# A change to a kernel

A Trainium2 kernel in raw Bass. Each change is traced through the code before it is run; then its result is given, and at the end why.

## The inputs

From the reference program:

~~~python
kernel_name = 'mk_metaformer_d1_conv_nchw256_r4_5e6be4'
~~~

The reference program's inputs, by name, type and shape:

~~~text
x: float32 [8, 64, 16, 16]
L0_conv_w_qkv: float32 [192, 64]
L0_conv_w_dw: float32 [192, 1, 5, 5]
L0_conv_w_pw: float32 [24, 8, 8]
L0_conv_w_proj: float32 [64, 128]
L0_conv_bn_gamma: float32 [64]
L0_conv_bn_beta: float32 [64]
L0_conv_bn_mean: float32 [64]
L0_conv_bn_var: float32 [64]
L0_ffn_Wg: float32 [64, 8]
L0_ffn_bg: float32 [8]
L0_ffn_W1: float32 [8, 64, 256]
L0_ffn_b1: float32 [8, 256]
L0_ffn_W2: float32 [8, 256, 64]
L0_ffn_b2: float32 [8, 64]
~~~

## The kernel

This version passes the check below. Parts that the changes do not touch are left out, as marked.

~~~python
from contextlib import ExitStack
import concourse.bass as bass
from concourse import mybir
import numpy as np
F32 = mybir.dt.float32
F32R = mybir.dt.float32r
ALU = mybir.AluOpType
ACT = mybir.ActivationFunctionType
AX = mybir.AxisListType
B, C, H, W = 8, 64, 16, 16
N = H * W
G, I = 24, 8
# ... lines 13 to 15 left out
HEADS = 16
HD = HEADS * I
HH = HD // 2
KW = HH + 1
NW = HD + HEADS
E, HID, KC = 8, 256, 2
PAIRS = B // 2
# ... lines 23 to 28 left out
C_PAR = C_HEAD + HEADS
# ... lines 30 to 51 left out
def build(nc, x, w_qkv, w_dw, w_pw, w_proj, vectors, wg, w1, b1, w2, b2, consts, select, out):
    ctx = ExitStack()
    with ctx:
        def sb(name, shape, dt=F32):
            return ctx.enter_context(nc.sbuf_tensor(name, shape, dt))
        def sem(name):
            return ctx.enter_context(nc.semaphore(name))
        X = sb("X", [128, 4 * N])
        CEN = sb("CEN", [128, 128])
        IDT = sb("IDT", [128, 128])
        CST = sb("CST", [128, C_END])
# ... lines 63 to 69 left out
        VEC = sb("VEC", [128, 4 * C + E])
        WG = sb("WG", [128, E])
        W1 = sb("W1", [128, E * HID])
        B1 = sb("B1", [128, E * KC])
# ... lines 74 to 80 stand in the diff
        WPS = sb("WPS", [128, 2, C])
        WPM = sb("WPM", [128, 1])
        WGS = sb("WGS", [128, 2, E], F32R)
        WT = sb("WT", [2 * OF_PART * E, PARTS, N])
# ... lines 85 to 96 left out
        MS = sb("MS", [128, 16, 3 * HD])
        MSQ = sb("MSQ", [128, PAIRS, 3, 8, BLOCK, I])
        HEADWISE = sb("HEADWISE", [128, 3 * 2 * 640 + 2 * 4 * 512])
        QP = HEADWISE[:, 0:3840].rearrange("p (q g s j t) -> p q g s j t", q=3, g=2, s=PAIRS, j=5)
        CV = HEADWISE[:, 3840:].rearrange("p (n r t) -> p n r t", n=2, r=4)
        XB = sb("XB", [128, 2, 16, C])
        XBM = sb("XBM", [128, 16])
        SQ2 = sb("SQ2", [128, 2, TILES, C + 1])
        KR = sb("KR", [128, PAIRS, 4, HD])
        VM = sb("VM", [128, PAIRS, 2, 4, 2, KW])
# ... lines 107 to 127 left out
        ATT = late(2, TILES, HD)
# ... lines 129 to 136 left out
                else hidden_more[:, slot - IN_MS, :]
        WH = W1[:, 0:2 * PT].rearrange("p (k t) -> p k t", k=2)
        outs = XP[:, :].rearrange("p (s n) -> p s n", s=PAIRS)
        PAR = CST[:, C_PAR:C_PAR + 2]
# ... lines 141 to 153 stand in the diff
        TOKEN_BANK = 5
        GATE_BANKS = 1, 4
        QUAD = 4
        WEIGHTED, ADDED_BY_POOL = 6, 4
        x_in, dw_in = [sem("x_in_0"), sem("x_in_1")], sem("dw_in")
        cst_in, sel_in, pw_in, wq_in = sem("cst_in"), sem("sel_in"), sem("pw_in"), sem("wq_in")
        ones_made, ident_made, centre_made = sem("ones_made"), sem("ident_made"), sem("centre_made")
        vec_in, w1_in, w2_in = sem("vec_in"), sem("w1_in"), sem("w2_in")
        b1_in, b2_in, wp_in = sem("b1_in"), sem("b2_in"), sem("wp_in")
        warm_set = sem("warm_set")
        pads_set = sem("pads_set")
        pwq_made, zeros_set = sem("pwq_made"), sem("zeros_set")
        rs_ready, rs_copied = sem("rs_ready"), sem("rs_copied")
        tokens_up, stats_done = sem("tokens_up"), sem("stats_done")
        wqc_ready, wqc_copied = sem("wqc_ready"), sem("wqc_copied")
        xp_v, xp_s, xp_p = sem("xp_v"), sem("xp_s"), sem("xp_p")
        var_ready, dev1_ready, r1_ready = sem("var_ready"), sem("dev1_ready"), sem("r1_ready")
        qkv_ready, scaled_v, scaled_s = sem("qkv_ready"), sem("scaled_v"), sem("scaled_s")
# ... lines 172 to 182 stand in the diff
        a_filled, a_read = ([sem(f"a_{k}{s}") for s in range(PAIRS)] for k in ("filled", "read"))
        b_filled, b_read = ([sem(f"b_{k}{s}") for s in range(PAIRS)] for k in ("filled", "read"))
        A_KV, A_NUM, A_ATTT, A_XT = 1, 2, 3, 4
        B_QT, B_NUM, B_PROJ = 1, 2, 3
        gate_ready, gate_read = sem("gate_ready"), sem("gate_read")
        gap_ready, exp_ready, wdn_ready = sem("gap_ready"), sem("exp_ready"), sem("wdn_ready")
        turned, wt_read, tokens_read, wt_out = sem("turned"), sem("wt_read"), sem("tokens_read"), sem("wt_out")
        wb_in = [[sem(f"wb_in_{slot}{ep}") for ep in range(E // 2)] for slot in range(2)]
        h_ready, gelu_done, w2_done, y_read = sem("h_ready"), sem("gelu_done"), sem("w2_done"), sem("y_read")
        out_ready, stored, added = sem("out_ready"), sem("stored"), sem("added")
        wh_in, weighted, biased = sem("wh_in"), sem("weighted"), sem("biased")
        v_chain = sem("v_chain")
        def in_token_order(k, first, last):
            pixels = slice(first, last)
            return (XP[:, 512 * k:512 * k + 512].rearrange("p (r q t) -> p r q t", q=4, r=4)[:, pixels],
                    X[:, 512 * k:512 * k + 512].rearrange("p (t q r) -> p r q t", q=4, r=4)[:, pixels])
        def pixel(j, rows):
            return XP[rows, 128 * j:128 * j + 128]
        def qkv_heads(j, h):
            pair, xr = divmod(j, 4)
            return (MSQ[:, 2 * h + pair, :, :, (xr + 2) % 4, :].rearrange("p q h i -> p h q i"),
                    PS[:, QKV_BANKS[j // 2][h], QKV * (j % 2):QKV * (j % 2) + QKV]
# ... lines 205 to 211 left out
        def second_half(s, kind):
            return PS[:, BACK_BANKS[s], :].rearrange("p (x k c) -> p k x c", k=2, x=4)[:, kind]
        def second_of_q(s, part):
            return (MS[:, 4 * s:4 * s + 4, HH:HD],
                    PS[:, BACK_Q_BANKS[s], :].rearrange("p (x k c) -> p k x c", k=2, x=4)[:, part])
        def head_columns(n, g):
            return PS[:, TURNED_BANKS[n][g], :].rearrange("p (s t) -> p s t", s=PAIRS)
        def blocks(n, g, first):
            return QP[:, 2 - n, g, :, first:first + 4, :].rearrange("p s j t -> p s (j t)")
        def masked_v(s, b):
            return (VM[:, s, 0, :, b, 0:HH].rearrange("p x (h i) -> p x h i", h=8), first_half(s, 2), PAR[:, b:b + 1])
# ... lines 223 to 225 left out
        def band_factors(q, g):
            return (BANDS[:, DY * (2 * q + g):DY * (2 * q + g) + DY, :]
                    .rearrange("p d (x o) -> p d x o", o=I),
                    RS[:, :, 3 * DY * g + DY * q:3 * DY * g + DY * q + DY].rearrange("p x d -> p d x").unsqueeze(3)
# ... lines 230 to 234 left out
        def _(sp):
            sp.dma_start(X[:, 0:2 * N], x[:, 0:2 * N]).then_inc(x_in[0], 16)
            sp.dma_start(X[:, 2 * N:4 * N], x[:, 2 * N:4 * N]).then_inc(x_in[1], 16)
            for h in range(2):
                sp.dma_start(WQ[C * h:C * h + C, :], w_qkv).then_inc(wq_in, 16)
            sp.dma_start(PW[:, :, :].rearrange("p g o -> p (g o)"),
                         w_pw.unsqueeze(0).broadcast_to([W, I, QKV])).then_inc(pw_in, 16)
            sp.dma_start(CST[:, :], consts).then_inc(cst_in, 16)
            sp.dma_start(VEC[:, :], vectors.unsqueeze(0).broadcast_to([128, 4 * C + E])).then_inc(vec_in, 16)
# ... lines 244 to 267 left out
            def spread_over_hidden():
                sp.wait_ge(w_low, 3)
                for k in range(2):
                    sp.dma_start(WH[:, k, :].rearrange("p (b n) -> p b n", b=2),
                                 spread[PAIRS - 1].rearrange("(b e) n -> e b n", b=2)[WEIGHTED + k].unsqueeze(0)
                                 .broadcast_to([128, 2, N])).then_inc(wh_in, 16)
# ... lines 274 to 289 left out
        def _(pool):
            pool.memset(WARM[:, :], 0.0).then_inc(warm_set, 1)
            pool.memset(IDT[:, :], 1.0).then_inc(ones_made, 1)
            pool.wait_ge(ones_made, 1)
            pool.affine_select(out=IDT[:, :], in_=IDT[:, :], pattern=[[1, 128]], compare_op=ALU.is_equal, fill=0.0,
# ... lines 295 to 314 left out
            pool.tensor_copy(VM[:, :, :, :, :, HH].rearrange("p s h r b -> p (s h r) b"),
                             PAR.unsqueeze(1).broadcast_to([128, 8 * PAIRS, 2])).then_inc(ones_set, 1)
# ... lines 317 to 325 left out
            for n in range(3):
                for g in range(2):
                    pool.tensor_tensor(*band_factors(2 - n, g), ALU.mult).then_inc(band_p, 1)
            pool.wait_ge(vec_in, 16)
            pool.tensor_scalar(INV[:, 0, :], VEC[:, 3 * C:4 * C], BN_EPS, None, ALU.add).then_inc(bn_guarded, 1)
            pool.wait_ge(bn_guarded, 1)
            pool.tensor_tensor(INV[:, 1, 0:C // 2], INV[:, 0, 0:C // 2], HALF[:, 0:C // 2], ALU.pow).then_inc(inv_ready, 1)
            pool.tensor_tensor(INV[:, 1, C // 2:C], INV[:, 0, C // 2:C], HALF[:, C // 2:C], ALU.pow).then_inc(inv_ready, 1)
            pool.wait_ge(scaled_v, 8)
            pool.wait_ge(scaled_s, 8)
            for s in range(PAIRS):
# ... lines 337 to 342 stand in the diff
            def exponential(part):
                tiles = SOFTMAX_PARTS[part]
                pool.wait_ge(gap_ready, part + 1)
                pool.tensor_tensor(GAP[:, 1, tiles], EULER[:, tiles], GAP[:, 0, tiles], ALU.pow).then_inc(exp_ready, 1)
# ... lines 347 to 354 left out
            for e in range(ADDED_BY_POOL):
# ... lines 356 to 358 left out
                pool.tensor_tensor(outs[:, s, :], outs[:, s, :], WY[:, e % 4, :], ALU.add).then_inc(added, 1)
        @block.scalar
        def _(act):
# ... lines 362 to 365 left out
            act.activation(*in_token_order(0, 3, 4), ACT.Copy).then_inc(xp_s, 1)
            act.wait_ge(x_in[1], 16)
            act.activation(*in_token_order(1, 2, 4), ACT.Copy).then_inc(xp_s, 1)
            def scale_qkv(j, h):
                act.wait_ge(qkv_ready, j // 2 + 1)
                to, of = qkv_heads(j, h)
                act.activation(to, of, ACT.Copy, scale=R1[:, j, h:h + 1]).then_inc(scaled_s, 1)
            def copy_rs():
                act.wait_ge(rs_ready, 1)
                act.activation(RS[:, :, :].rearrange("p x d -> p (x d)"), PS[:, RS_BANK, 0:SHIFTS * 2 * 3 * DY], ACT.Copy)\
                    .then_inc(rs_copied, 1)
# ... lines 377 to 385 stand in the diff
            def place_own(n, g):
                act.wait_ge(heads_turned, 2 * n + g + 1)
                act.activation(blocks(n, g, 0), head_columns(n, g), ACT.Copy, scale=CST[:, C_OWN:C_OWN + 1]).then_inc(qp_s, 1)
            def take_conv(n):
                for r in (2, 3):
                    act.wait_ge(conv_ready, 4 * n + r + 1)
                    act.activation(CV[:, n, r, :], PS[:, CONV_BANKS[n][r], :], ACT.Copy).then_inc(cv_s, 1)
            def split_high():
                act.preload_act_table(ACT.Gelu)
                act.wait_ge(w1_in, 64)
                act.activation(W1H[:, :], W1[:, :], ACT.Copy).then_inc(w_high, 1)
                act.activation(WGS[:, 0, :], WG[:, :], ACT.Copy).then_inc(w_high, 1)
            def first_k(s):
                act.activation(KR[:, s, :, 0:HH].rearrange("p x (h i) -> p x h i", h=8), first_half(s, 1), ACT.Relu)\
                    .then_inc(k_first, 1)
            def second_heads(s):
                act.wait_ge(back_turned, s + 1)
                for b in range(2):
                    act.activation(VM[:, s, 1, :, b, 0:HH], second_half(s, 0), ACT.Copy, scale=PAR[:, b:b + 1])
                act.activation(KR[:, s, :, HH:HD], second_half(s, 1), ACT.Relu).then_inc(second_by_s, 1)
# ... lines 406 to 410 left out
            act.wait_ge(scaled_s, 8)
            for s in range(PAIRS):
                first_k(s)
# ... lines 414 to 430 stand in the diff
                    act.wait_ge(b_filled[s - 2], B_NUM)
                for b in range(2):
                    i = act.activation(
                        QT[:, s % 2, b, :].rearrange("p (y q r) -> p r q y", q=4, r=4),
                        PS[:, CHAIN_BANK[s] + 1, :].rearrange("p (r q b y) -> p b r q y", r=4, q=4, b=2)[:, b],
                        ACT.Relu)
                i.then_inc(b_read[s], 1)
            def copy_attt(s):
                act.wait_ge(a_filled[s], A_ATTT)
                if s >= 2:
                    act.wait_ge(b_filled[s - 2], B_PROJ)
                act.activation(ATTT[:, s % 2, :], PS[:, CHAIN_BANK[s], :], ACT.Copy).then_inc(a_read[s], 1)
            def square_xc(s):
                act.wait_ge(sq2_wanted, s + 1)
                if s >= 2:
                    act.wait_ge(v2_ready, s - 1)
                act.activation(SQ2[:, s % 2, :, 0:C], XC2[:, s % 2], ACT.Square, scale=C ** -0.5).then_inc(sq2_ready, 1)
            def copy_xs(s):
                act.wait_ge(a_filled[s], A_XT)
                act.activation(XS[:, s, :], PS[:, CHAIN_BANK[s], :], ACT.Copy).then_inc(a_read[s], 1)
            def read_tokens(s):
                act.wait_ge(turned, s + 1)
                if s % OF_PART == 0:
                    act.activation(WT[:, s // OF_PART, :], PS[0:2 * OF_PART * E, TOKEN_BANK, N:2 * N], ACT.Copy)\
                        .then_inc(wt_read, 1)
                act.activation(outs[:, s, :], PS[:, TOKEN_BANK, 0:N], ACT.Copy).then_inc(tokens_read, 1)
            def gelu(s, e):
                for k in range(KC * e, KC * e + KC):
                    n = KC * E * s + k
                    act.wait_ge(h_ready, n + 1)
                    if n >= HRING:
                        act.wait_ge(w2_done, (n - HRING) // KC + 1)
# ... lines 463 to 477 stand in the diff
            gelu(0, 1)
            copy_xs(1)
            gelu(0, 2)
            square_xc(3)
            gelu(0, 3)
            copy_xs(2)
# ... lines 484 to 487 left out
            copy_xs(3)
# ... lines 489 to 499 left out
        def _(dve):
            chain = [0]
            def link(i):
                chain[0] += 1
                i.then_inc(v_chain, 1)
                dve.wait_ge(v_chain, chain[0])
# ... lines 506 to 508 left out
            def statistics(k):
                for jp in (2 * k, 2 * k + 1):
                    dve.wait_ge(tokens_up, jp + 1)
                    for n in range(4):
                        i = dve.bn_stats(STATS[:, 4 * jp + n, :], PS[:, STATS_BANKS[jp], C * n:C * n + C])
# ... lines 514 to 519 left out
            dve.tensor_tensor(VAR1[:, 0, :], STATS[:, :, 1], STATS[:, :, 4], ALU.subtract)
            link(dve.tensor_tensor(VAR1[:, 1, :], STATS[:, :, 2], STATS[:, :, 5], ALU.add))
            link(dve.scalar_tensor_tensor(out=VAR1[:, 2, :], in0=VAR1[:, 0, :], scalar=0.25, in1=VAR1[:, 0, :],
                                          op0=ALU.mult, op1=ALU.mult))
            dve.scalar_tensor_tensor(out=VAR1[:, 3, :], in0=VAR1[:, 1, :], scalar=1.0 / C, in1=VAR1[:, 2, :],
                                     op0=ALU.mult, op1=ALU.add).then_inc(var_ready, 1)
            dve.wait_ge(var_ready, 1)
            dve.wait_ge(dev1_ready, 1)
            link(dve.reciprocal(NWT[:, 0, :], DEV1[:, :]))
            link(dve.scalar_tensor_tensor(out=NWT[:, 1, :], in0=VAR1[:, 3, :], scalar=LN_C_EPS, in1=NWT[:, 0, :],
                                          op0=ALU.add, op1=ALU.mult))
            link(dve.scalar_tensor_tensor(out=NWT[:, 2, :], in0=NWT[:, 1, :], scalar=-0.5, in1=NWT[:, 0, :],
                                          op0=ALU.mult, op1=ALU.mult))
            dve.scalar_tensor_tensor(out=R1[:, :, :].rearrange("p j h -> p (j h)"), in0=NWT[:, 2, :], scalar=1.5,
                                     in1=NWT[:, 0, :], op0=ALU.add, op1=ALU.mult).then_inc(r1_ready, 1)
            dve.wait_ge(r1_ready, 1)
            def scale_qkv(j):
                dve.wait_ge(qkv_ready, j // 2 + 1)
                to, of = qkv_heads(j, 0)
                dve.tensor_scalar(to, of, R1[:, j, 0:1], None, ALU.mult).then_inc(scaled_v, 1)
            for j in range(8):
                scale_qkv(j)
            def place_before(n, g):
                dve.wait_ge(qp_s, 2 * n + g + 1)
                dve.wait_ge(zeros_set, 1)
                dve.scalar_tensor_tensor(out=blocks(n, g, 1), in0=head_columns(n, g), scalar=CST[:, C_BEFORE:C_BEFORE + 1],
                                         in1=blocks(n, g, 1), op0=ALU.mult, op1=ALU.add).then_inc(qp_v, 1)
            def take_conv(n):
                for r in (0, 1):
                    dve.wait_ge(conv_ready, 4 * n + r + 1)
                    dve.tensor_copy(CV[:, n, r, :], PS[:, CONV_BANKS[n][r], :]).then_inc(cv_v, 1)
            def split_low(part):
                cols = slice(E * HID // 2 * part, E * HID // 2 * (part + 1))
                dve.tensor_tensor(W1L[:, cols], W1[:, cols], W1H[:, cols].bitcast(F32), ALU.subtract).then_inc(w_low, 1)
            def first_v(s):
                for b in range(2):
                    dve.tensor_scalar(*masked_v(s, b), None, ALU.mult).then_inc(v_first, 1)
# ... lines 557 to 564 stand in the diff
                dve.tensor_tensor(to, of, to, ALU.add).then_inc(q_added, 1)
            def normalisation():
                dve.wait_ge(inv_ready, 2)
# ... lines 568 to 592 stand in the diff
                place_before(n, 1)
# ... lines 594 to 608 stand in the diff
                    dve.wait_ge(b_filled[s - 2], B_NUM)
                kv = PS[:, CHAIN_BANK[s], 0:2 * KW].rearrange("p (b v) -> p b v", b=2)
                own = CST[:, C_HEAD:C_HEAD + HEADS].unsqueeze(1)
                for half in range(2):
                    rows, heads = slice(HH * half, HH * half + HH), slice(8 * half, 8 * half + 8)
                    dve.tensor_tensor(KV[rows, s % 2, :, rows].rearrange("p b (h v) -> p b h v", v=I),
                                      kv[rows, :, 0:HH].rearrange("p b (h v) -> p b h v", v=I),
                                      own[rows, :, heads].unsqueeze(3).broadcast_to([HH, 2, 8, I]), ALU.mult)
                dve.tensor_tensor(KV[:, s % 2, :, HD:NW], kv[:, :, HH:KW].broadcast_to([128, 2, HEADS]),
                                  own.broadcast_to([128, 2, HEADS]), ALU.mult).then_inc(a_read[s], 1)
            def attend(s):
                dve.wait_ge(a_filled[s], A_NUM)
                dve.wait_ge(b_filled[s], B_NUM)
                nd = PS[:, CHAIN_BANK[s]:CHAIN_BANK[s] + 2, 0:2 * NW].rearrange("p k (t v) -> p k t v", t=2)
                link(dve.tensor_scalar(DEN[:, 0, :, :].rearrange("p (k t) h -> p k t h", k=2), nd[:, :, :, HD:NW],
                                       ATT_EPS, None, ALU.add))
                link(dve.reciprocal(DEN[:, 1, :, :].rearrange("p t h -> p (t h)"),
                                    DEN[:, 0, :, :].rearrange("p t h -> p (t h)")))
                if s >= 2:
                    dve.wait_ge(a_filled[s - 2], A_ATTT)
                for k, read in enumerate((a_read[s], b_read[s])):
                    dve.tensor_tensor(
                        ATT[:, s % 2, 2 * k:2 * k + 2, :].rearrange("p t (h v) -> p t h v", v=I),
                        nd[:, k, :, 0:HD].rearrange("p t (h v) -> p t h v", v=I),
                        DEN[:, 1, 2 * k:2 * k + 2, :].unsqueeze(3).broadcast_to([128, 2, HEADS, I]), ALU.mult)\
                        .then_inc(read, 1)
            def projected(s):
                return PS[:, CHAIN_BANK[s] + 1, :].rearrange("p (t k c) -> p k t c", t=TILES, k=2)
            def centre(s):
# ... lines 638 to 640 left out
                dve.tensor_tensor(XC2[:, s % 2], projected(s)[:, 1], XB[:, 1, TILES * s:TILES * s + TILES, :], ALU.add)\
                    .then_inc(sq2_wanted, 1)
            def whole(s):
                dve.tensor_tensor(X2[:, 2 * s:2 * s + 2].rearrange("p h b c -> p b h c"),
                                  projected(s)[:, 0].rearrange("p (b h) c -> p b h c", b=2),
                                  XB[:, 0, TILES * s:TILES * s + TILES, :].rearrange("p (b h) c -> p b h c", b=2),
                                  ALU.add).then_inc(b_read[s], 1)
            def variance(s):
                dve.wait_ge(sq2_ready, s + 1)
                dve.tensor_reduce(SM[:, s, 0, :], SQ2[:, s % 2], AX.X, ALU.add).then_inc(v2_ready, 1)
            def scale(s):
                dve.wait_ge(r2_ready, s + 1)
                dve.wait_ge(sq2_wanted, s + 1)
                if s >= 2:
                    dve.wait_ge(a_filled[s - 2], A_XT)
                dve.tensor_tensor(XHL[:, s % 2, :, 0, :].bitcast(F32R), XC2[:, s % 2],
                                  SM[:, s, 1, :].unsqueeze(2).broadcast_to([128, TILES, C]), ALU.mult).then_inc(hi_ready, 1)
            def low(s):
                dve.wait_ge(hi_ready, s + 1)
                for t in range(TILES):
                    i = dve.scalar_tensor_tensor(out=XHL[:, s % 2, t, 1, :].bitcast(F32R), in0=XC2[:, s % 2, t],
                                                 scalar=SM[:, s, 1, t:t + 1], in1=XHL[:, s % 2, t, 0, :],
                                                 op0=ALU.mult, op1=ALU.subtract)
                i.then_inc(xh_ready, 1)
            def read_gates(part):
# ... lines 666 to 672 left out
                dve.tensor_tensor(logits, of[:, 1], logits, ALU.add).then_inc(gate_read, 1)
                dve.wait_ge(gate_read, part + 1)
            def gaps(part):
# ... lines 676 to 679 left out
                dve.tensor_tensor(GAP[:, 0, tiles], LARGEST[:, tiles, 1], LARGEST[:, tiles, 0],
                                  ALU.subtract).then_inc(gap_ready, 1)
# ... lines 682 to 707 left out
            def combine(s, ep):
# ... lines 709 to 722 left out
                def add_up(e):
                    dve.wait_ge(y_read, E * s + e + 1)
                    i = dve.tensor_tensor(outs[:, s, :], outs[:, s, :], WY[:, e % 4, :], ALU.add)
                    if e == E - 1:
                        i.then_inc(out_ready, 1)
                    else:
                        link(i)
# ... lines 730 to 734 left out
            def weigh_hidden(e):
                dve.wait_ge(wh_in, 32)
                for k in range(KC):
                    n = KC * (E * (PAIRS - 1) + e) + k
                    dve.wait_ge(gelu_done, n + 1)
                    i = dve.tensor_tensor(hidden(n), hidden(n), WH[:, e - WEIGHTED, :], ALU.mult)
                i.then_inc(weighted, 1)
            def add_biases():
# ... lines 743 to 746 left out
                for e in range(WEIGHTED, E):
                    i = dve.scalar_tensor_tensor(out=outs[:, s, :], in0=WB[:, s % 2, e, :], scalar=B2[:, e:e + 1],
                                                 in1=outs[:, s, :], op0=ALU.mult, op1=ALU.add)
                    if e == E - 1:
                        i.then_inc(biased, 1)
                    else:
                        link(i)
            def weigh_last(e):
# ... lines 755 to 761 left out
                dve.scalar_tensor_tensor(out=WY[:, e % 4, :], in0=PS[:, bank, at:end],
                                         scalar=B2[:, e:e + 1], in1=WB[:, s % 2, e, :], op0=ALU.add, op1=ALU.mult)\
                    .then_inc(y_read, 1)
            def finish():
                s = PAIRS - 1
                dve.wait_ge(added, ADDED_BY_POOL)
                for e in range(ADDED_BY_POOL, WEIGHTED):
                    dve.wait_ge(y_read, E * s + e + 1)
                    link(dve.tensor_tensor(outs[:, s, :], outs[:, s, :], WY[:, e % 4, :], ALU.add))
# ... lines 771 to 797 stand in the diff
            low(1)
            variance(2)
            centre(3)
            whole(3)
            scale(2)
            low(2)
            read_gates(0)
            gaps(0)
            variance(3)
            places(0)
            softmax(0)
            scale(3)
            low(3)
# ... lines 811 to 827 left out
        def _(pe):
            def mm(bank, cols, lhsT, rhs, start, stop, parts=128):
                return pe.matmul(PS[0:parts, bank, cols[0]:cols[1]], lhsT, rhs, start=start, stop=stop)
            pe.wait_ge(warm_set, 1)
            def warm_up(count, bank):
                for _ in range(count):
                    mm(bank, (0, 128), WARM[:, :], WARM[:, :], True, True)
            def warm_up_tiles(height, columns):
                for row in range(128 // height):
                    for col in range(4):
                        strip = slice(height * row, height * row + height)
                        pe.matmul(PS[32 * col:32 * col + 32, TILE_BANKS[row % 2], 0:columns], WARM[strip, 0:32],
                                  WARM[strip, 0:128] if columns == 128 else
                                  WARM[strip, :].unsqueeze(1).broadcast_to([height, columns // 128, 128]),
                                  start=True, stop=True)
            warm_up(WARM_UPS, WARM_BANK)
            warm_up_tiles(64, 512)
            def turn_tokens(k):
                pe.wait_ge(xp_v, k + 1)
                for j in range(4 * k, 4 * k + 4):
# ... lines 848 to 851 left out
                    i = pe.transpose(PS[:, STATS_BANKS[j // 2], 128 * (j % 2):128 * (j % 2) + 128],
                                     pixel(j, slice(0, 128)), IDT[:, :])
# ... lines 854 to 859 left out
            def rs():
                pe.wait_ge(sel_in, 16)
                pe.wait_ge(dw_in, 16)
                for n in range(SHIFTS):
                    for r in range(4):
                        at = 2 * 3 * DY * n
                        i = pe.matmul(PS[32 * r:32 * r + 32, RS_BANK, at:at + 2 * 3 * DY].rearrange("p (g d) -> p g d", g=2),
# ... lines 867 to 872 stand in the diff
                        rows = slice(C * h, C * h + C)
                        i = mm(QKV_BANKS[jp][h], (QKV * (j % 2), QKV * (j % 2) + QKV),
                               pixel(j, rows), WQC[rows, :], True, True)
                i.then_inc(qkv_ready, 1)
            pe.wait_ge(ident_made, 1)
            turn_tokens(0)
            warm_up(1, WARM_BANK)
# ... lines 880 to 892 stand in the diff
                    for s in pairs:
                        i = pe.transpose(PS[:, TURNED_BANKS[n][g], 128 * s:128 * s + 128],
# ... lines 895 to 926 stand in the diff
                rows = slice(32 * r, 32 * r + 32)
                at = BLOCK * I * (1 - after)
                return pe.matmul(
                    PS[32 * c:32 * c + 32, CONV_BANKS[n][r], :].rearrange("p (t y) -> p t y", y=H)[:, :, y0:y1],
# ... lines 931 to 967 left out
            turn_heads(0, (1, 3), True)
            turn_heads(1, (1, 3), True)
            turn_heads(2, range(PAIRS), True)
# ... lines 971 to 988 stand in the diff
                    for half in (0, 1) if r % 2 == 0 else (1, 0):
                        rows = slice(HH * half, HH * half + HH)
                        i = pe.matmul(PS[rows, CHAIN_BANK[s], 0:2 * KW], KR[:, s, r, rows],
                                      VM[:, s, half, r].rearrange("p b v -> p (b v)"), start=r == 0, stop=r == 3)
                i.then_inc(a_filled[s], 1)
            def qt(s):
                pe.wait_ge(q_first, 2 * PAIRS)
                pe.wait_ge(q_added, s + 1)
                for r in range(4):
                    i = pe.transpose(PS[:, CHAIN_BANK[s] + 1, 128 * r:128 * r + 128], MS[:, 4 * s + r, 0:HD], IDT[:, :])
                i.then_inc(b_filled[s], 1)
            def num(s):
                pe.wait_ge(a_read[s], A_KV)
                pe.wait_ge(b_read[s], B_QT)
                for t in range(TILES):
                    i = mm(CHAIN_BANK[s] + t // 2, (NW * (t % 2), NW * (t % 2) + NW),
                           QT[:, s % 2, t // 2, 128 * (t % 2):128 * (t % 2) + 128], KV[:, s % 2, t // 2, :], True, True)
                    if t == 1:
                        i.then_inc(a_filled[s], 1)
                i.then_inc(b_filled[s], 1)
            def attt(s):
                pe.wait_ge(a_read[s], A_NUM)
                pe.wait_ge(b_read[s], B_NUM)
                for t in range(TILES):
                    i = pe.transpose(PS[:, CHAIN_BANK[s], 128 * t:128 * t + 128], ATT[:, s % 2, t, :], IDT[:, :])
                i.then_inc(a_filled[s], 1)
            def proj(s):
                pe.wait_ge(a_read[s], A_ATTT)
                pe.wait_ge(wps_ready, 1)
                for t in range(TILES):
                    i = mm(CHAIN_BANK[s] + 1, (128 * t, 128 * t + 128), ATTT[:, s % 2, 128 * t:128 * t + 128],
                           WPS[:, :, :].rearrange("p k c -> p (k c)"), True, True)
                i.then_inc(b_filled[s], 1)
            def xt(s):
                pe.wait_ge(xh_ready, s + 1)
                for t in range(TILES):
                    i = pe.transpose(PS[:, CHAIN_BANK[s], 128 * t:128 * t + 128],
                                     XHL[:, s % 2, t].rearrange("p k c -> p (k c)"), IDT[:, :])
                i.then_inc(a_filled[s], 1)
# ... lines 1028 to 1040 left out
            def tokens(s):
# ... lines 1042 to 1045 left out
                if s % OF_PART == 0:
                    pe.wait_ge(wdn_ready, 2 * (s // OF_PART) + 2)
                    for half in range(2):
                        pe.transpose(PS[0:2 * OF_PART * E, TOKEN_BANK, N + 128 * half:N + 128 * half + 128],
                                     WDN[:, half, s:s + OF_PART].rearrange("p s b e -> p (s b e)"), IDT[:, :])
                for half in range(2):
                    i = pe.transpose(PS[:, TOKEN_BANK, 128 * half:128 * half + 128],
                                     X2[:, 2 * s + half].rearrange("p b c -> p (b c)"), IDT[:, :])
# ... lines 1054 to 1070 left out
            def second_layer(s, e):
# ... lines 1072 to 1093 left out
                for k, b in ((0, 0), (0, 1), (1, 1), (1, 0)):
                    i = pe.matmul(PS[C * b:C * b + C, bank, at:end],
                                  W2[:, KC * e + k, :], hidden(KC * (E * s + e) + k)[:, N * b:N * b + N],
# ... lines 1097 to 1121 stand in the diff
            first_layer(0, 1)
            proj(3)
            xt(1)
            first_layer(0, 2)
            gate(0)
            first_layer(0, 3)
            xt(2)
# ... lines 1129 to 1134 left out
            xt(3)
# ... lines 1136 to 1191 left out
~~~

## The check

Each version is built for the chip and then run in the instruction-level simulator with its race detector on. The run must end, and the outputs must be finite and agree with the reference within bounds. A version can fail by a data race, a semaphore race, a deadlock, NaN or inf, wrong values, a read of memory that it has not written, or a refusal by the build. The simulator fills memory that was never written with NaN and refuses most reads of bytes that still belong to an earlier tile. The race detector takes semaphore waits and drains, with what follows from them, as order. Queue order serves between TensorE's matmuls and transposes, except in the row-tile case below; on another engine it does not order a compute instruction's write after an earlier compute instruction's read, whatever the distance. It also counts as data races, when nothing orders them, two engines on one PSUM bank and 32-partition quadrant, reads included; two matmuls from different row tiles of one tiling mode into one bank and quadrant; and two Pool instructions in which different Q7 cores both read or both write the same 16 partitions, the cores being counted from each operand's start partition. A wait on an engine's compute instruction covers its earlier compute instructions. Most reads of SBUF or PSUM bytes last written under another tensor's name are refused, padding included.

## Change 1, to the kernel above

~~~diff
--- before.py
+++ after.py
@@ -74,7 +74,8 @@
         W2 = sb("W2", [128, E * KC, C])
         B2 = sb("B2", [128, E])
         INV = sb("INV", [128, 2, C])
-        BIAS = sb("BIAS", [128, C])
+        BIAS = sb("BIAS", [128, 2, C])
+        BIASM = sb("BIASM", [128, 1])
         HALF = sb("HALF", [128, C])
         EULER = sb("EULER", [128, 16])
         EPS1 = sb("EPS1", [128, 1])
@@ -141,13 +142,13 @@
         PS = ctx.enter_context(nc.psum_tensor("PS", [128, 8, 512], F32))
         SOFTMAX_PARTS = slice(0, OF_PART * TILES), slice(OF_PART * TILES, PAIRS * TILES)
         STATS_BANKS, WQC_BANK, WARM_BANK = (0, 1, 6, 2), 7, 7
-        WARM_UPS, WARM_UPS_BEFORE_QKV, WARM_UPS_BEFORE_CONV, TILE_BANKS = 3, 6, 4, (7, 5)
+        WARM_UPS, WARM_UPS_BEFORE_CONV, TILE_BANKS = 3, 4, (7, 5)
         RS_BANK = 3
-        XT_BANKS = (6, 2)
+        XT_BANKS = (4, 5)
         QKV_BANKS = (0, 1), (2, 6), (3, 4), (5, 7)
         TURNED_BANKS = (0, 1), (2, 6), (3, 4)
         CONV_BANKS = (5, 7, 0, 1), (6, 2, 3, 4)
-        BACK_BANKS, BACK_Q_BANKS = (0, 1, 5, 7), (3, 4, 5, 2)
+        BACK_BANKS, BACK_Q_BANKS = (7, 0, 5, 4), (3, 1, 2, 3)
         CHAIN_BANK = (6, 0, 2, 4)
         H_FEW, H_MANY, FEW = (6, 7), (0, 1, 6, 7), 6
         Y_BANKS, LAST_Y_BANKS = (2, 3, 4), (2, 3, 4, 5, 6, 7, 0, 1)
@@ -172,11 +173,12 @@
         heads_turned, qp_v, qp_s = sem("heads_turned"), sem("qp_v"), sem("qp_s")
         band_p, conv_ready, cv_v, cv_s = sem("band_p"), sem("conv_ready"), sem("cv_v"), sem("cv_s")
         back_turned, q_turned, q_first, q_placed, q_added = sem("back_turned"), sem("q_turned"), sem("q_first"), sem("q_placed"), sem("q_added")
-        xt_ready, xb_ready = sem("xt_ready"), sem("xb_ready")
+        xt_ready, xb_copied, xb_centred = sem("xt_ready"), sem("xb_copied"), sem("xb_centred")
+        bias_ready, xb_whole = sem("bias_ready"), sem("xb_whole")
         bn_guarded, inv_ready, wps_ready = sem("bn_guarded"), sem("inv_ready"), sem("wps_ready")
         w_high, w_low = sem("w_high"), sem("w_low")
         ones_set, k_first, v_first = sem("ones_set"), sem("k_first"), sem("v_first")
-        second_by_v, second_by_s = sem("second_by_v"), sem("second_by_s")
+        second_by_v, second_by_s, k_second = sem("second_by_v"), sem("second_by_s"), sem("k_second")
         sq2_wanted, sq2_ready = sem("sq2_wanted"), sem("sq2_ready")
         v2_ready, r2_ready = sem("v2_ready"), sem("r2_ready")
         xh_ready, hi_ready = sem("xh_ready"), sem("hi_ready")
@@ -337,6 +339,10 @@
                 for x in (0, 2):
                     pool.tensor_copy(MS[:, 4 * s + x:4 * s + x + 2, 0:HH].rearrange("p x (h i) -> p x h i", h=8),
                                      first_half(s, 0)[:, 2 - x:4 - x]).then_inc(q_first, 1)
+            pool.wait_ge(bias_ready, 1)
+            pool.wait_ge(xb_centred, 2)
+            pool.tensor_tensor(XB[:, 0, :, :], XB[:, 0, :, :], BIAS[:, 0:1, :].broadcast_to([128, 16, C]), ALU.add)\
+                .then_inc(xb_whole, 1)
             def deviation(s):
                 pool.wait_ge(v2_ready, s + 1)
                 pool.tensor_tensor(SM[:, s, 1, :], SM[:, s, 0, :], HALF[:, 0:TILES], ALU.pow).then_inc(r2_ready, 1)
@@ -377,9 +383,15 @@
             act.wait_ge(wqc_ready, 1)
             act.activation(WQC[:, :], PS[:, WQC_BANK, 0:QKV], ACT.Copy).then_inc(wqc_copied, 1)
             copy_rs()
+            def take_input(k):
+                act.wait_ge(xt_ready, k + 1)
+                act.activation(XB[:, 0, :, :].rearrange("p (h t) c -> p t h c", h=2)[:, 4 * k:4 * k + 4],
+                               PS[:, XT_BANKS[k], :].rearrange("p (t h c) -> p t h c", t=4, h=2), ACT.Copy).then_inc(xb_copied, 1)
+            take_input(0)
             act.wait_ge(var_ready, 1)
             act.wait_ge(pads_set, 5)
             act.activation(DEV1[:, :], VAR1[:, 3, :], ACT.Sqrt, bias=EPS1[:, :]).then_inc(dev1_ready, 1)
+            take_input(1)
             act.wait_ge(r1_ready, 1)
             for j in range(8):
                 scale_qkv(j, 1)
@@ -414,17 +426,14 @@
             split_high()
             take_conv(0)
             take_conv(1)
-            second_heads(2)
-            second_heads(3)
             def place_q(s):
                 act.wait_ge(q_turned, s + 1)
                 to, of = second_of_q(s, 0)
                 act.activation(to, of, ACT.Copy).then_inc(q_placed, 1)
+            act.wait_ge(back_turned, 1)
+            act.activation(KR[:, 0, :, HH:HD], second_half(0, 1), ACT.Relu).then_inc(k_second, 1)
             place_q(0)
-            place_q(1)
             second_heads(1)
-            place_q(2)
-            place_q(3)
             def relu_qt(s):
                 act.wait_ge(b_filled[s], B_QT)
                 if s >= 2:
@@ -463,15 +472,19 @@
                     act.activation(hidden(n), PS[:, h_bank(n), :], ACT.Gelu, bias=B1[:, k:k + 1]).then_inc(gelu_done, 1)
             act.wait_ge(b1_in, 16)
             relu_qt(0)
+            place_q(1)
+            place_q(2)
+            second_heads(3)
+            copy_attt(0)
+            place_q(3)
             relu_qt(1)
-            copy_attt(0)
+            square_xc(0)
             relu_qt(2)
+            copy_attt(1)
             relu_qt(3)
-            square_xc(0)
-            copy_attt(1)
+            copy_xs(0)
+            square_xc(1)
             copy_attt(2)
-            square_xc(1)
-            copy_xs(0)
             gelu(0, 0)
             square_xc(2)
             copy_attt(3)
@@ -557,8 +570,11 @@
             def second_heads(s):
                 dve.wait_ge(back_turned, s + 1)
                 for b in range(2):
-                    dve.tensor_scalar(VM[:, s, 1, :, b, 0:HH], second_half(s, 0), PAR[:, b:b + 1], None, ALU.mult)
-                dve.tensor_scalar(KR[:, s, :, HH:HD], second_half(s, 1), 0.0, None, ALU.max).then_inc(second_by_v, 1)
+                    i = dve.tensor_scalar(VM[:, s, 1, :, b, 0:HH], second_half(s, 0), PAR[:, b:b + 1], None, ALU.mult)
+                    if s == 0 and b == 1:
+                        i.then_inc(second_by_v, 1)
+                if s > 0:
+                    dve.tensor_scalar(KR[:, s, :, HH:HD], second_half(s, 1), 0.0, None, ALU.max).then_inc(second_by_v, 1)
             def second_q(s):
                 dve.wait_ge(q_placed, s + 1)
                 to, of = second_of_q(s, 1)
@@ -568,25 +584,27 @@
                 dve.wait_ge(vec_in, 16)
                 dve.wait_ge(wp_in, 16)
                 link(dve.tensor_tensor(INV[:, 0, :], INV[:, 1, :], VEC[:, 0:C], ALU.mult))
-                link(dve.tensor_tensor(BIAS[:, :], VEC[:, 2 * C:3 * C], INV[:, 0, :], ALU.mult))
-                link(dve.tensor_tensor(BIAS[:, :], VEC[:, C:2 * C], BIAS[:, :], ALU.subtract))
+                link(dve.tensor_tensor(BIAS[:, 1, :], VEC[:, 2 * C:3 * C], INV[:, 0, :], ALU.mult))
+                dve.tensor_tensor(BIAS[:, 0, :], VEC[:, C:2 * C], BIAS[:, 1, :], ALU.subtract).then_inc(bias_ready, 1)
                 link(dve.tensor_tensor(WPS[:, 0, :], WP[:, :], INV[:, 0, :], ALU.mult))
                 link(dve.tensor_reduce(WPM[:, :], WPS[:, 0, :], AX.X, ALU.add))
                 dve.scalar_tensor_tensor(out=WPS[:, 1, :], in0=WPM[:, :].broadcast_to([128, C]), scalar=-1.0 / C,
                                          in1=WPS[:, 0, :], op0=ALU.mult, op1=ALU.add).then_inc(wps_ready, 1)
-            def residual():
-                for k in range(2):
-                    dve.wait_ge(xt_ready, k + 1)
-                    i = dve.tensor_tensor(
-                        XB[:, 0, :, :].rearrange("p (h t) c -> p t h c", h=2)[:, 4 * k:4 * k + 4],
-                        PS[:, XT_BANKS[k], :].rearrange("p (t h c) -> p t h c", t=4, h=2),
-                        BIAS[:, :].unsqueeze(1).unsqueeze(1).broadcast_to([128, 4, 2, C]), ALU.add)
-                    i.then_inc(xb_ready, 1)
+                dve.wait_ge(bias_ready, 1)
+                link(dve.tensor_reduce(BIASM[:, :], BIAS[:, 0, :], AX.X, ALU.add))
+                link(dve.scalar_tensor_tensor(out=BIAS[:, 1, :], in0=BIASM[:, :].broadcast_to([128, C]), scalar=-1.0 / C,
+                                              in1=BIAS[:, 0, :], op0=ALU.mult, op1=ALU.add))
+            def input_means():
+                dve.wait_ge(xb_copied, 2)
+                dve.tensor_reduce(XBM[:, :], XB[:, 0, :, :], AX.X, ALU.add).then_inc(xb_centred, 1)
+            def centred_input():
+                dve.wait_ge(xb_centred, 1)
+                dve.scalar_tensor_tensor(out=XB[:, 1, :, :], in0=XBM[:, :].unsqueeze(2).broadcast_to([128, 16, C]),
+                                         scalar=-1.0 / C, in1=XB[:, 0, :, :], op0=ALU.mult, op1=ALU.add).then_inc(xb_centred, 1)
             def centred_residual():
-                dve.wait_ge(xb_ready, 2)
-                link(dve.tensor_reduce(XBM[:, :], XB[:, 0, :, :], AX.X, ALU.add))
-                link(dve.scalar_tensor_tensor(out=XB[:, 1, :, :], in0=XBM[:, :].unsqueeze(2).broadcast_to([128, 16, C]),
-                                              scalar=-1.0 / C, in1=XB[:, 0, :, :], op0=ALU.mult, op1=ALU.add))
+                dve.wait_ge(xb_centred, 2)
+                dve.tensor_tensor(XB[:, 1, :, :], XB[:, 1, :, :], BIAS[:, 1:2, :].broadcast_to([128, 16, C]), ALU.add)\
+                    .then_inc(xb_centred, 1)
             dve.wait_ge(cst_in, 16)
             for n in range(3):
                 place_before(n, 0)
@@ -594,15 +612,16 @@
             dve.wait_ge(scaled_s, 8)
             for s in range(PAIRS):
                 first_v(s)
+            input_means()
             dve.wait_ge(w_high, 2)
             split_low(0)
             split_low(1)
             dve.tensor_tensor(WGS[:, 1, :], WG[:, :], WGS[:, 0, :].bitcast(F32), ALU.subtract).then_inc(w_low, 1)
+            centred_input()
             take_conv(0)
             normalisation()
+            centred_residual()
             take_conv(1)
-            second_heads(0)
-            residual()
             def read_kv(s):
                 dve.wait_ge(a_filled[s], A_KV)
                 if s >= 2:
@@ -771,27 +790,30 @@
                 dve.wait_ge(w2_done, E * PAIRS)
                 bank, at, end = y_part(s, WEIGHTED)
                 dve.tensor_tensor(outs[:, s, :], PS[:, bank, at:end], outs[:, s, :], ALU.add).then_inc(out_ready, 1)
+            second_heads(0)
             second_q(0)
+            second_heads(2)
+            read_kv(0)
             second_q(1)
-            read_kv(0)
             second_q(2)
+            attend(0)
+            read_kv(1)
             second_q(3)
-            centred_residual()
-            read_kv(1)
-            attend(0)
-            read_kv(2)
+            dve.wait_ge(xb_centred, 3)
+            dve.wait_ge(xb_whole, 1)
             attend(1)
             centre(0)
             whole(0)
             variance(0)
+            read_kv(2)
+            scale(0)
+            low(0)
             attend(2)
             read_kv(3)
-            scale(0)
-            low(0)
             centre(1)
             whole(1)
+            variance(1)
             attend(3)
-            variance(1)
             centre(2)
             whole(2)
             scale(1)
@@ -867,6 +889,12 @@
                                       SEL[:, I * (SHIFTS - 1 - n):I * (SHIFTS - 1 - n) + BLOCK * I],
                                       WD[:, :].rearrange("k (g r d) -> k r g d", g=2, r=4)[:, r], start=True, stop=True)
                 i.then_inc(rs_ready, 1)
+            def turn_input():
+                for t in range(8):
+                    i = pe.transpose(PS[:, XT_BANKS[t // 4], 128 * (t % 4):128 * (t % 4) + 128],
+                                     X[:, 128 * t:128 * t + 128], IDT[:, :])
+                    if t % 4 == 3:
+                        i.then_inc(xt_ready, 1)
             def qkv(jp):
                 for j in (2 * jp, 2 * jp + 1):
                     for h in (0, 1) if j % 2 == 0 else (1, 0):
@@ -880,13 +908,15 @@
             turn_tokens(1)
             centre_weights()
             rs()
-            warm_up(WARM_UPS_BEFORE_QKV, TILE_BANKS[1])
+            turn_input()
             pe.wait_ge(wqc_copied, 1)
             pe.wait_ge(stats_done, 2)
             qkv(0)
             qkv(1)
             pe.wait_ge(rs_copied, 1)
+            pe.wait_ge(xb_copied, 1)
             qkv(2)
+            pe.wait_ge(xb_copied, 2)
             qkv(3)
             def turn_heads(n, pairs, last):
                 for g in range(2):
@@ -895,32 +925,26 @@
                                          MSQ[:, s, 2 - n, 4 * g:4 * g + 4].rearrange("p h x i -> p (h x i)"), IDT[:, :])
                     if last:
                         i.then_inc(heads_turned, 1)
-            def turn_back():
-                pe.wait_ge(cv_v, 2)
-                pe.wait_ge(cv_s, 2)
-                for s in range(PAIRS):
-                    for r in range(4):
-                        i = pe.transpose(PS[:, BACK_BANKS[s], :].rearrange("p (x k r o) -> p r k x o", x=4, k=4, r=4)[:, r],
-                                         CV[:, 0, r, 128 * s:128 * s + 128], IDT[:, :])
-                    i.then_inc(back_turned, 1)
-            def turn_back_q():
-                pe.wait_ge(cv_v, 4)
-                pe.wait_ge(cv_s, 4)
-                for s in range(PAIRS):
-                    if s == 2:
-                        pe.wait_ge(second_by_s, 1)
-                    if s == 3:
-                        pe.wait_ge(xb_ready, 2)
-                    for r in range(4):
-                        i = pe.transpose(PS[:, BACK_Q_BANKS[s], :].rearrange("p (x k r o) -> p r k x o", x=4, k=4, r=4)[:, r],
-                                         CV[:, 1, r, 128 * s:128 * s + 128], IDT[:, :])
-                    i.then_inc(q_turned, 1)
-            def turn_input():
-                for t in range(8):
-                    i = pe.transpose(PS[:, XT_BANKS[t // 4], 128 * (t % 4):128 * (t % 4) + 128],
-                                     X[:, 128 * t:128 * t + 128], IDT[:, :])
-                    if t % 4 == 3:
-                        i.then_inc(xt_ready, 1)
+            def turn_back(s):
+                if s == 0:
+                    pe.wait_ge(cv_v, 2)
+                    pe.wait_ge(cv_s, 2)
+                if BACK_BANKS[s] == CONV_BANKS[1][3]:
+                    pe.wait_ge(cv_s, 4)
+                for r in range(4):
+                    i = pe.transpose(PS[:, BACK_BANKS[s], :].rearrange("p (x k r o) -> p r k x o", x=4, k=4, r=4)[:, r],
+                                     CV[:, 0, r, 128 * s:128 * s + 128], IDT[:, :])
+                i.then_inc(back_turned, 1)
+            def turn_back_q(s):
+                if s == 0:
+                    pe.wait_ge(cv_v, 4)
+                    pe.wait_ge(cv_s, 4)
+                if s == 3:
+                    pe.wait_ge(q_added, 1)
+                for r in range(4):
+                    i = pe.transpose(PS[:, BACK_Q_BANKS[s], :].rearrange("p (x k r o) -> p r k x o", x=4, k=4, r=4)[:, r],
+                                     CV[:, 1, r, 128 * s:128 * s + 128], IDT[:, :])
+                i.then_inc(q_turned, 1)
             LINES = (PAD, 0, 1, 3, 4)
             def tap(n, r, c, q, g, after, dy, first, last):
                 y0, y1 = max(0, PAD - dy), min(H, H + PAD - dy)
@@ -971,18 +995,20 @@
             warm_up(WARM_UPS_BEFORE_CONV, TILE_BANKS[1])
             conv_vk()
             conv_q()
-            turn_back()
-            pe.wait_ge(cv_v, 4)
-            turn_input()
-            turn_back_q()
+            turn_back(0)
+            turn_back(1)
+            turn_back_q(0)
+            turn_back(2)
             def kv(s):
                 pe.wait_ge(k_first, PAIRS)
                 pe.wait_ge(v_first, 2 * PAIRS)
                 pe.wait_ge(ones_set, 1)
                 if s == 0:
-                    pe.wait_ge(second_by_v, 1)
+                    pe.wait_ge(k_second, 1)
+                if s in (0, 2):
+                    pe.wait_ge(second_by_v, s // 2 + 1)
                 else:
-                    pe.wait_ge(second_by_s, (3, 1, 2)[s - 1])
+                    pe.wait_ge(second_by_s, s // 2 + 1)
                 if s >= 2:
                     pe.wait_ge(q_added, PAIRS)
                 for r in range(4):
@@ -1097,25 +1123,27 @@
                                   start=begins and k == 0, stop=ends and k == KC - 1)
                 i.then_inc(w2_done, 1)
             kv(0)
-            pe.wait_ge(second_by_s, 2)
             qt(0)
+            turn_back(3)
+            turn_back_q(1)
+            turn_back_q(2)
+            num(0)
             kv(1)
-            pe.wait_ge(xb_ready, 2)
+            turn_back_q(3)
             qt(1)
-            num(0)
+            attt(0)
+            num(1)
+            proj(0)
             kv(2)
-            num(1)
-            attt(0)
             qt(2)
+            attt(1)
             qt(3)
-            proj(0)
             num(2)
-            attt(1)
             kv(3)
             proj(1)
+            xt(0)
             attt(2)
             num(3)
-            xt(0)
             proj(2)
             first_layer(0, 0)
             attt(3)
~~~

### Trace

1. The hunks, in diff order.
- `BIAS` grows to [128, 2, C] (256 bytes more per partition); `BIASM` is new, 4 bytes.
- Constants: `WARM_UPS_BEFORE_QKV` is dropped, `XT_BANKS` is (4, 5), `BACK_BANKS` is (7, 0, 5, 4), `BACK_Q_BANKS` is (3, 1, 2, 3).
- Semaphores: `xb_ready` goes; `xb_copied`, `xb_centred`, `bias_ready`, `xb_whole` and `k_second` come.
- Pool adds BIAS to XB half 0.
- ACT gains `take_input(0)` and `take_input(1)`. It loses `second_heads(2)`, gains a KR read of pair 0 with `k_second`, and its later calls are reordered.
- DVE `second_heads(0)` loses the KR part and increments on b == 1.
- DVE `normalisation` gains the BIAS mean. `residual` is replaced by `input_means`, `centred_input` and `centred_residual`. The DVE tail is reordered.
- PE: `turn_input` moves before `qkv(0)`, two `xb_copied` waits appear, `turn_back` and `turn_back_q` go per pair, `kv` waits change, and the chain is reordered.

2. Early banks. `turn_input` writes bank 4 for t = 0..3 and bank 5 for t = 4..7, giving xt_ready 1 and 2. Could `qkv` overwrite unread data? `qkv(2)` uses banks (3, 4) behind `rs_copied` 1 and `xb_copied` 1; `qkv(3)` uses (5, 7) behind `xb_copied` 2. ACT alone increments `xb_copied`, in order. Bank 5 was last touched by the `warm_up_tiles` matmuls, on PE, and the transposes are full-height. rs uses bank 3. Closed by `pe.wait_ge(xb_copied, 2)`. The X loads are covered through `xp_v` in `turn_tokens(1)` as far as printed; the DVE lines behind it are left out.

3. Does `take_input` stall something in a cycle? `take_input(0)` and `take_input(1)` need only PE, whose `turn_input` has no wait. ACT then reaches the `r1_ready` wait, and DVE's `var_ready` does not depend on `xb_copied`. No cycle.

4. XB. ACT writes all of half 0 (8 t by 2 h = 16 blocks). DVE `input_means` waits `xb_copied` 2, reads half 0 and gives `xb_centred` 1. `centred_input` waits 1, reads half 0, writes half 1 and gives 2. Pool waits `bias_ready` 1 and `xb_centred` 2 before it rewrites half 0, so both reads are over. `centred_residual` waits 2 and gives 3. DVE waits `xb_centred` 3 and `xb_whole` 1 before `centre(0)`. Pool's operands are SBUF only, on the same 128 partitions. Closed.

5. BIAS. Row 1 is written as mean times scale under a `link`, read to make row 0 (`bias_ready`), then rewritten after `dve.wait_ge(bias_ready, 1)` and the `BIASM` link. The rewrite is itself linked before `centred_residual`. Pool reads row 0 only. Closed.

6. Turn-back banks. `turn_back(0)` writes bank 7 = CONV_BANKS[0][1]. That bank is read by DVE `take_conv(0)` r = 1, so `cv_v` 2 covers it. Pair 1 takes bank 0 (`cv_s` 2) and pair 2 takes bank 5 (`cv_v` 2). Pair 3 takes bank 4 = CONV_BANKS[1][3], which meets the condition and waits `cv_s` 4. `turn_back_q(0)` takes bank 3 behind `cv_s` 4; banks 1 and 2 follow. `turn_back_q(3)` reuses bank 3 behind `q_added` 1, given after both the ACT and DVE reads of pair 0. PE writes are safe.

7. Readers of those banks. Can ACT and DVE both read one bank with no order? For q, ACT's `place_q(s)` reads part 0 and DVE's `second_q(s)` waits `q_placed` s + 1 first, so the two reads are ordered. For pair 1 (bank 0) and pair 3 (bank 4), ACT alone reads through `second_heads`; for pair 2 (bank 5), DVE alone.

8. Pair 0 is different. ACT runs:
`act.wait_ge(back_turned, 1)`
`act.activation(KR[:, 0, :, HH:HD], second_half(0, 1), ACT.Relu).then_inc(k_second, 1)`
DVE runs `second_heads(0)`: `dve.wait_ge(back_turned, s + 1)` with s = 0, then two `tensor_scalar` reads of `second_half(0, 0)`. `second_half` is `PS[:, BACK_BANKS[s], :]` with k selecting columns, so both engines read bank 7 on all 128 partitions. The columns differ, but the bank and all four quadrants are the same.

9. Is there an order by some other wait? `k_second` is waited on only by PE in `kv(0)`. `second_by_v` 1 is waited on only by PE. DVE's next wait on ACT is `q_placed` 1 in `second_q(0)`, after the DVE reads. ACT's last printed waits before its read are `conv_ready` (in `take_conv(1)`) and `back_turned` 1, neither following the DVE reads. `back_turned` 1 needs `cv_v` 2 and `cv_s` 2, all earlier than either read. So neither direction is ordered. Both engines are released by the same increment, so overlap in time is also likely. The Trainium skill's PSUM page states that ScalarE and VectorE reads of one bank and quadrant collide, disjoint columns included, and corrupt the data read. The check counts this as a data race. In the earlier version DVE alone read pair 0.

10. Chain reuse. `kv(0)` writes bank 6, free by `cv_v` 4. `qt(0)` overwrites bank 7 after `k_second` 1 and `second_by_v` 1. `kv(1)` in bank 0 waits `second_by_s` 1; `kv(2)` in bank 2 waits `second_by_v` 2 and `q_added` 4; `qt(2)` uses bank 3 and `qt(3)` bank 5 after those; `kv(3)` in bank 4 waits `second_by_s` 2. All closed. `qt(1)` in bank 1 waits `q_added` 2.

11. Deadlock in the new order? `num(0)` needs `read_kv(0)` and `relu_qt(0)`. DVE reaches `read_kv(0)` after `second_heads(2)`, whose `turn_back(2)` precedes `kv(0)`. `second_q(1)` and `second_q(2)` need turns issued before `num(0)`. `second_q(3)` needs `place_q(3)`, which follows `copy_attt(0)`; that needs `attt(0)`, whose `attend(0)` precedes `second_q(3)` on DVE. `square_xc(0)` needs `centre(0)` behind `attend(1)` and `proj(0)`; `relu_qt(1)` and `copy_attt(0)` come earlier on ACT. `copy_xs(0)` needs `low(0)` and `xt(0)`; PE's `num(2)` needs `read_kv(2)`, before `scale(0)`, and `relu_qt(2)`, before `copy_xs(0)`. No cycle appears.

12. Weighing: the only fault found is the unordered ACT and DVE reads of PSUM bank 7 for pair 0. It exists on every schedule, since no wait links them, and it comes before any output. The forecast is a data race in the form of a PSUM bank conflict.

Verdict before the run: it fails with a data race (chance of passing: 4 in 100).

### Result

The version failed with a data race.

~~~text
PsumBankConflict: PSUM bank conflict (core 0): Activation READ(PS) and the earlier DVE READ(PS) both use PSUM bank 7, partitions 0-31, and nothing orders them: the earlier instruction is DVE instruction #68 and engine Activation is only synchronized with DVE instructions through #55.
Prior Instruction I-630 : DVE TensorScalarPtr out=[dt.float32@VM_set+585:[[4160, 128], [130, 4], [1, 64]]] in=[dt.float32@PS_set+3584:[[4096, 128], [128, 4], [1, 64]], dt.float32@CST_set+17:[[28, 128], [1, 1]]] op0=AluOpType.mult reverse0=False op1=AluOpType.bypass reverse1=False apply_transpose=False is_tensor_scalar_addr=False is_scalar_tensor_tensor=False is_tensor_tensor_scan=False negate_second_output=False  update:S[second_by_v]++1
Current Instruction I-259 : ACT Activation wait:S[back_turned]>=1 out=[dt.float32@KR_set+64:[[2048, 128], [128, 4], [1, 64]]] in=[dt.float32@PS_set+3648:[[4096, 128], [128, 4], [1, 64]], 0, 1, 0] func=ActivationFunctionType.Relu  update:S[k_second]++1
Prior Instruction Traceback:
  File
~~~

## Trying a fix

Steps 8 and 9 found this: DVE I-630, carrying `second_by_v`, and ACT I-259, carrying `k_second`, read bank 7; Activation knows DVE only through #55, not #68. ACT must wait for `second_by_v` 1, because DVE waits for ACT only later. The other pairs' reads are single-engine or ordered.

~~~diff
--- before.py
+++ after.py
@@ -432,4 +432,5 @@
                 act.activation(to, of, ACT.Copy).then_inc(q_placed, 1)
             act.wait_ge(back_turned, 1)
+            act.wait_ge(second_by_v, 1)
             act.activation(KR[:, 0, :, HH:HD], second_half(0, 1), ACT.Relu).then_inc(k_second, 1)
             place_q(0)
~~~

`second_by_v` 1 sits on DVE's second read of pair 0, so it covers both reads before ACT touches bank 7. DVE reaches them before `second_q(0)` needs `place_q(0)`, so no cycle arises. The second increment follows the first on DVE, so the count is safe. The remaining risk is a hidden second fault: `attend(0)` and `relu_qt(0)` now write before `turn_back_q(3)` reads CV, and the placement of their tensors is left out. Chance of passing: 77 in 100.

The patched version passed the check.

The pass confirms that the wait on `second_by_v` orders ACT's read of bank 7 after both DVE reads; it was not run on a chip. It cures the fault. It gives up the overlap of these reads, and it also holds ACT's `KR` read behind what DVE does before its own reads, such as `normalisation()` and `take_conv(1)`. A DVE wait on `k_second` would serve too. Two statements need correcting. DVE waits for ACT earlier as well: `dve.wait_ge(w_high, 2)`. Nothing printed puts `attend(0)` before `turn_back_q(3)`, which waits for `q_added` 1.

## Why change 1 failed

The deciding rule, in the check's statement and in the Trainium skill's PSUM page, is that two engines may not touch one bank and quadrant unordered, reads included. Before the change DVE's `second_heads(0)` took both the `VM` and the `KR` part, so queue order on one engine was enough. A chip is exposed as well: by that page, overlapping ScalarE and VectorE reads raise `PSUM_COLLISION` and mostly return wrong data. Whether they overlap there was not run.

The trace in hindsight. Steps 8 and 9 hold and decided it; the message names the pair they found. The patched version keeps the XB and BIAS chain, the new banks, the `KR` read on ACT and the reordered PE, ACT and DVE sequences, so its pass bears out the conclusions of steps 2 to 6, 10 and 11 for the simulator: no deadlock and no further race. Step 2 rested partly on left-out DVE lines behind `xp_v`, as it said. Step 11 took `centre(0)` to need `proj(0)`, while the opening lines of `centre` are left out. Step 12 named no second fault, and none showed.

To carry over. When a change moves part of one engine's PSUM reads to another engine, compare the bank and quadrant of both readers, not their columns, and look for an order between the two reads, by one wait or by a chain of waits; a common producer and a common later consumer order neither.
